# A change to a kernel

A Trainium2 kernel in raw Bass. Each change is traced through the code before it is run; then its result is given, and at the end why.

## The inputs

From the reference program:

~~~python
kernel_name = 'mk_prb_d1_jaxref_r8_b5fa3d'
~~~

The reference program's inputs, by name, type and shape:

~~~text
L0_attn_x: float32 [16, 256, 256]
L0_attn_gamma: float32 [256]
L0_attn_beta: float32 [256]
L0_attn_W1: float32 [128, 256]
L0_attn_b1: float32 [128]
L0_attn_W2: float32 [64, 128]
L0_attn_b2: float32 [64]
L0_attn_W3: float32 [1, 64]
L0_attn_b3: float32 [1]
L0_attn_Wqkv: float32 [192, 256]
L0_attn_bqkv: float32 [192]
L0_attn_Wout: float32 [256, 64]
L0_attn_bout: float32 [256]
L0_ffn_router: float32 [256, 8]
L0_ffn_w_up_gate: float32 [8, 256, 352]
L0_ffn_w_down: float32 [8, 176, 256]
L0_ffn_shared_w_up_gate: float32 [256, 1408]
L0_ffn_shared_w_down: float32 [704, 256]
~~~

## The kernel

This version passes the check below. Parts that the changes do not touch are left out, as marked.

~~~python
import concourse.bass as bass
from concourse import mybir
from contextlib import ExitStack
def lsn_attention_moe_block(
    nc: bass.Bass,
    x_d: bass.AP,
    gamma_d: bass.AP,
    beta_d: bass.AP,
    w1t_d: bass.AP,
    b1_d: bass.AP,
    w2t_d: bass.AP,
    b2_d: bass.AP,
# ... lines 13 to 24 left out
):
# ... lines 26 to 30 left out
    AX = mybir.AxisListType.X
    ds = bass.ds
    P = 128
    NB, S, D = x_d.shape
    DC = D // P
    NT = NB * S // P
    HALVES = S // P
    F1, G2 = w2t_d.shape
    KD = woutt_d.shape[0]
    HEADS, HD = 32, KD // 32
    TOPK = max(1, int(S * 0.1))
    ROUNDS = (TOPK + 7) // 8
    EPS = 1e-5
    SCALE = float(HD) ** -0.5
    E = router_d.shape[1]
    TOKENS = NB * S
    CAP = -(-TOKENS * 2 * 5 // (E * 4))
    SLOTS = E * CAP
    I = wdn_d.shape[1]
# ... lines 50 to 54 left out
    UNIT = 4
    STEP_ROWS = 2 * UNIT
    STEPS = P // STEP_ROWS
    BSTEPS = HALVES * STEPS
    R1 = 4
    R2 = 4
    NPE = CAP // P
# ... lines 62 to 67 left out
    kv_dram = nc.dram_tensor("kv_rows", (TOKENS, 2 * KD), f32, kind="Internal").ap()
    slot_dram = nc.dram_tensor("slot_inputs", (SLOTS, D), f32, kind="Internal").ap()
    yslot_dram = nc.dram_tensor("slot_outputs", (SLOTS, D), f32, kind="Internal").ap()
    ctx = ExitStack()
    with ctx:
# ... lines 73 to 78 left out
        qao = sb("qao", [P, NT, KD])
        w1t = sb("w1t", [P, DC, F1])
        wqkvt = sb("wqkvt", [P, DC, 3 * KD])
        router = sb("router", [P, DC, E])
# ... lines 83 to 89 left out
        bqkv = sb("bqkv", [P, 3 * KD])
# ... lines 91 to 93 left out
        ones = sb("ones", [P, P])
        iota8 = sb("iota8", [P, E])
        batch_row = sb("batch_row", [P, NB])
        route_w = sb("route_w", [P, NT, 2])
        slot_get = sb("slot_get", [P, NT, 2], u32)
        slot_put = sb("slot_put", [P, NT * 2], u32)
        ARENA = 31392
        arena = sb("arena", [P, ARENA])
        arena_at = nc.sbuf_base - 4 * ARENA
        taken = [0]
        def halves(name, n, *dims):
            pair = []
            for half in ("high", "low"):
                pair.append(nc.alloc_sbuf_tensor_at(f"{name}_{half}", [P, *dims], f32r, offset=arena_at + 4 * taken[0]))
                part(n)
            return pair
        def part(n, *dims):
            at = taken[0]
            taken[0] = at + n
            assert taken[0] <= ARENA
            view = arena[:, at:at + n]
            if len(dims) == 1:
                return view.rearrange("p (a b) -> p a b", a=dims[0])
            if len(dims) == 2:
                return view.rearrange("p (a b c) -> p a b c", a=dims[0], b=dims[1])
            return view
        hneg = part(TOKENS)
        hb = part(TOKENS)
        rows_base = taken[0]
        r1 = part(R1 * STEP_ROWS * S, R1, STEP_ROWS)
        r2 = part(R2 * 2 * 512, R2)
        attn_base = taken[0]
        kvg = part(2 * TOPK * 2 * KD, 2, TOPK)
        prod = part(TOPK * KD, TOPK)
        sc = part(TOPK * HEADS, TOPK)
        pv = part(TOPK * KD, TOPK)
        z0 = part(S)
        z1 = part(S)
        pair_end = taken[0]
        top8 = sb("top8", [P, ROUNDS, 8])
        idx8 = sb("idx8", [P, ROUNDS, 8], u32)
        gidx = sb("gidx", [P, 2, ROUNDS * 8], u32)
        smax = sb("smax", [P, HEADS])
        sden = sb("sden", [P, HEADS])
        srec = sb("srec", [P, HEADS])
        aosum = sb("aosum", [P, KD])
        taken[0] = rows_base
        xn1s = part(HALVES * D, HALVES)
# ... lines 142 to 153 stand in the diff
        logits = part(NT * E, NT)
        best = part(NT * E, NT)
        besti = part(NT * E, NT).bitcast(u32)
        expert = part(NT * 2, NT)
        dlog = part(NT)
        edlog = part(NT)
        eden = part(NT)
        hot = [part(NT * E, NT) for _ in range(2)]
        hots = part(NT * E, NT)
        filled = part(NT * E, NT)
        base = part(NT * E, NT)
        hotpos = [part(NT * E, NT) for _ in range(2)]
        pos = part(NT * 2, NT)
        posc = part(NT * 2, NT)
        slotf = part(NT * 2, NT)
        over = part(NT * 2, NT)
        valid = part(NT * 2, NT)
        assert taken[0] <= attn_base + 2 * TOPK * 2 * KD
        taken[0] = 0
        xe = [part(2 * D, 2) for _ in range(GPE)]
        wug = part(DC * 2 * I, DC)
        wdn = part(2 * D, 2)
        wug_r, wdn_r = [], []
        for i in range(2):
            wug_r.append(halves(f"wug{i}", DC * 2 * I, DC, 2 * I))
            wdn_r.append(halves(f"wdn{i}", 2 * D, 2, D))
            if i == 0:
                assert taken[0] <= 2 * TOKENS
        xTe_r = [halves(f"xTe{i}", DC * 256, DC, 256) for i in range(2)]
        sge = [part(2 * 256, 2) for _ in range(2)]
        hTe_r = [halves(f"hTe{i}", 2 * 256, 2, 256) for i in range(2)]
        oute = [part(2 * D, 2) for _ in range(2)]
        experts_end = taken[0]
        swug = part(DC * 2 * J, DC)
        swdn = part((JC + 1) * D, JC + 1)
        assert taken[0] <= attn_base
        taken[0] = attn_base
# ... lines 191 to 193 left out
        taken[0] = 0
# ... lines 195 to 199 left out
        aos = part(CT * KD, CT)
        assert taken[0] <= experts_end
# ... lines 202 to 204 left out
        ps = ctx.enter_context(nc.psum_tensor("ps", [P, 8, 512], f32))
        ps_t1 = ps[:, 0, :].rearrange("p (c s) -> p c s", c=DC)
        ps_t2 = ps[:, 1, :].rearrange("p (c s) -> p c s", c=DC)
        ps_h = ps[:, 2, 0:S]
        ps_qkv = ps[:, 3, :].rearrange("p (h n) -> p h n", h=HALVES)
        ps_logit = ps[:, 4, 0:HALVES * E].rearrange("p (h n) -> p h n", h=HALVES)
        ps_before = ps[:, 7, 0:NT * E].rearrange("p (t e) -> p t e", e=E)
        ps_count = ps[:, 7, NT * E:2 * NT * E].rearrange("p (t e) -> p t e", e=E)
# ... lines 213 to 219 left out
        def ps_sim(h):
            return ps[:, 6 + h, 0:S]
# ... lines 222 to 234 left out
        ln_step = [sem(f"ln{r + 1}_step") for r in range(2)]
# ... lines 236 to 244 left out
        qkv_ready = sem("qkv_ready")
        qkv_saved = sem("qkv_saved")
        kv_stored = sem("kv_stored")
        staged = sem("staged")
        xT1_kept = sem("xT1_kept")
        slots_zeroed = sem("slots_zeroed")
        route_step = sem("route_step")
        hot_ready = sem("hot_ready")
        dlog_ready = sem("dlog_ready")
        exp_routed = sem("exp_routed")
        counts_ready = sem("counts_ready")
        route_done = sem("route_done")
# ... lines 257 to 305 left out
        START = 1
        started = [*ln_step, logits_ready, logits_saved, t1_ready, t2_ready, xT1s_ready, xn2T_ready, h_saved, qkv_ready, qkv_saved, kv_stored,
# ... lines 308 to 310 left out
        LN = [4 * HALVES + 1, 3 * HALVES + 1]
# ... lines 312 to 314 left out
        GROUPS = STEPS // 2
        def dve_rows(s):
            return 6 if s % STEPS < 4 else 5
        passed = {name: sem(f"{name}_passed") for name in ("dve", "pe", "pool")}
        def wait_alone(eng, name, what, value):
            eng.wait_ge(what, value)
            eng.sem_inc(passed[name], 1)
# ... lines 322 to 332 left out
        def _(sp):
# ... lines 334 to 336 left out
            for s in started:
                sp.sem_inc(s, START)
# ... lines 339 to 362 left out
            def store_batch(b):
                sp.dma_start(zv[:, ds(b, 1), :].rearrange("p k n -> p (k n)"), zeros).then_inc(slots_zeroed, 16)
                sp.wait_ge(qkv_saved, START + b * 2 + 2)
                sp.dma_start(kv_dram[ds(b * S, S), :].rearrange("(h p) n -> p h n", p=P), kvs)\
                  .then_inc(kv_stored, 16)
# ... lines 368 to 373 left out
            sp.wait_ge(route_done, 1)
            sp.wait_ge(ln_step[0], START + NB * LN[0])
            def stage(b):
                sp.dma_start(xstage[:, :, :], xn1[:, ds(b * HALVES, HALVES), :]).then_inc(staged, 16)
                sp.dma_start(istage[:, :], slot_put[:, ds(b * (HALVES * 2), HALVES * 2)]).then_inc(staged, 16)
# ... lines 379 to 384 left out
            def expert_rows(dram, j, g):
                return dram[ds((j * 2 + g // GPE) * CAP, CAP), :].rearrange("(p n) d -> p n d", p=P)[:, 2 * (g % GPE):2 * (g % GPE) + 2, :]
# ... lines 387 to 414 left out
            sp.dma_start(swdn[0:KD, JC, :], woutt_d).then_inc(shared_loaded, 16)
            sp.dma_start(swdn[KD:KD + TAIL, JC, :], swdn_d[JC * P:J, :]).then_inc(shared_loaded, 16)
            expert_pair(0, True, False)
            with sp.Fori(1, E // 2 - 1) as j:
                expert_pair(j, False, False)
            expert_pair(E // 2 - 1, False, True)
            for g in (GB - 2, GB - 1):
                store_group(E // 2 - 1, g)
            sp.wait_ge(xt_done, GB * (E // 2))
# ... lines 424 to 434 left out
        def _(pool):
# ... lines 436 to 439 left out
            nc.gpsimd.memset(ones[:, :], 1.0).then_inc(made, 1)
            nc.gpsimd.memset(neg_half, -0.5).then_inc(made, 1)
            pool.wait_ge(made, 6)
            nc.gpsimd.affine_select(out=ident[:, :], in_=ident[:, :], compare_op=ALU.not_equal, fill=1.0, base=0,
                                    pattern=[[-1, P]], channel_multiplier=1).then_inc(made, 1)
            nc.gpsimd.affine_select(out=earlier[:, :], in_=earlier[:, :], compare_op=ALU.is_gt, fill=0.0, base=0,
                                    pattern=[[1, P]], channel_multiplier=-1).then_inc(made, 1)
            nc.gpsimd.iota(iota8[:, :], pattern=[[1, E]], base=0, channel_multiplier=0,
                           allow_small_or_imprecise_dtypes=True).then_inc(made, 1)
            nc.gpsimd.iota(batch_row[:, :], pattern=[[S, NB]], base=0, channel_multiplier=0,
                           allow_small_or_imprecise_dtypes=True).then_inc(made, 1)
            def inverse_root(b, r):
                pool.wait_ge(ln_step[r], START + b * LN[r] + (2 * HALVES + 1))
                nc.gpsimd.tensor_tensor(rstd[:, r, :], veps[:, r, :], neg_half, ALU.pow).then_inc(rstd_ready[r], 1)
# ... lines 454 to 458 left out
            pool.wait_ge(kv_stored, START + 16 * NB)
            pool.wait_ge(slots_zeroed, 16 * NB)
            def scatter_tile(b, h):
                if h == 0:
                    wait_alone(pool, "pool", staged, b * 32 + 32)
                for k in range(2):
                    pool.indirect_dma_start(
                        out=slot_dram, out_offset=bass.IndirectOffsetOnAxis(ap=istage[:, 2 * h + k:2 * h + k + 1], axis=0),
                        in_=xstage[:, h, :], in_offset=None, bounds_check=SLOTS - 1, oob_is_err=False).then_inc(scattered, 16)
            def gather_tile(t, h, first):
                wait_alone(pool, "pool", sim_copied, t + 1)
                nc.gpsimd.affine_select(out=z0, in_=z0, compare_op=ALU.not_equal, fill=0.0, base=P * h,
                                        pattern=[[-1, S]], channel_multiplier=1).then_inc(diag_cleared, 1)
# ... lines 472 to 482 left out
                nc.gpsimd.tensor_tensor(prod, kvg[:, h, :, 0:KD],
                                        qao[:, ds(t, 1), :].to_broadcast([P, TOPK, KD]), ALU.mult)\
# ... lines 485 to 494 left out
            def split(parts, high_done, low_done, before):
                for i, (w, high, low) in enumerate(parts):
                    nc.gpsimd.tensor_copy(high, w).then_inc(high_done, 1)
                    wait_alone(pool, "pool", high_done, before + (i + 1))
                    nc.gpsimd.tensor_tensor(low, w, high.bitcast(f32), ALU.subtract).then_inc(low_done, 1)
                    wait_alone(pool, "pool", low_done, before + (i + 1))
            with pool.Fori(2, E // 2) as j:
# ... lines 502 to 513 left out
            with pool.Fori(0, NCH) as c:
# ... lines 515 to 517 left out
                nc.gpsimd.tensor_tensor(xT_r[1][:, :, :], xT1[:, :, ds(c * (CT * P), CT * P)], xT_r[0][:, :, :].bitcast(f32),
                                        ALU.subtract).then_inc(xT_split, 1)
                pool.wait_ge(down_done, GB * (E // 2))
                pool.wait_ge(y_stored[0], 16 * GB // 2 * (E // 2))
                pool.wait_ge(y_stored[1], 16 * GB // 2 * (E // 2))
# ... lines 523 to 525 left out
                nc.gpsimd.tensor_copy(ysidx[:, :, :], slot_get[:, ds(c * CT, CT), :]).then_inc(ysidx_ready, 1)
# ... lines 527 to 533 left out
                nc.gpsimd.tensor_tensor(resid, resid, xn1[:, ds(c * CT, CT), :], ALU.add).then_inc(resid_ready, 1)
                pool.wait_ge(resid_ready, c * 2 + 1)
                nc.gpsimd.tensor_tensor(resid, resid, bout[:, :].unsqueeze(1).to_broadcast([P, CT, D]), ALU.add)\
                    .then_inc(resid_ready, 1)
        @block.tensor
        def _(pe):
            pe.wait_ge(consts_loaded, CONSTS)
            pe.wait_ge(made, 10)
            def transpose_first(b):
                pe.wait_ge(ln_step[0], START + b * LN[0] + (LN[0] - HALVES))
# ... lines 544 to 556 left out
            def transpose_second(b):
                pe.wait_ge(ln_step[1], START + b * LN[1] + LN[1])
# ... lines 559 to 563 left out
            def project(b):
# ... lines 565 to 570 left out
                for h in range(HALVES):
                    for c in range(DC):
                        last = nc.tensor.matmul(ps_qkv[:, h, 0:3 * KD], xn2T[:, c, h * P:(h + 1) * P], wqkvt[:, c, :],
                                                start=(c == 0), stop=(c == DC - 1))
                last.then_inc(qkv_ready, 1)
            transpose_first(0)
            router_logits(0)
            with pe.Fori(0, NB - 1) as b:
                transpose_first(b + 1)
                transpose_second(b)
                router_logits(b + 1)
                project(b)
            transpose_second(NB - 1)
            project(NB - 1)
            pe.wait_ge(h_saved, START + 2 * NB)
            pe.wait_ge(qkv_saved, START + 2 * NB)
            def count_choices():
                pe.wait_ge(hot_ready, 1)
                hv = hots.rearrange("p t e -> p (t e)")
                nc.tensor.matmul(ps[:, 7, 0:NT * E], earlier[:, :], hv, start=True, stop=True)
                nc.tensor.matmul(ps[:, 7, NT * E:2 * NT * E], ones[:, :], hv, start=True, stop=True).then_inc(counts_ready, 1)
            def layer2(b, s, first):
                pe.wait_ge(r1_dve, b * BSTEPS + (s + 1))
                pe.wait_ge(r1_act, b * BSTEPS + (s + 1))
                if not (first and s < PS2):
                    pe.wait_ge(r2_done, b * BSTEPS + (ps2_before(s) + 1))
                for u in range(2):
                    for v in range(2):
                        last = nc.tensor.matmul(ps_l2(s)[v * G2:(v + 1) * G2, u, :], w2t[:, :],
                                                r1[:, s % R1, 4 * u + 2 * v:4 * u + 2 * v + 2, :], start=True, stop=True)
                last.then_inc(l2_done, 1)
            def layer3(steps, s):
                pe.wait_ge(r2_done, steps)
                q, h = s % STEPS // 2, s // STEPS
                for a in range(2):
                    for c in range(4):
                        at = 32 - (UNIT * q + a)
                        last = nc.tensor.matmul(ps_sim(h)[32 * c:32 * c + 32, :], w3win[:, at:at + 32],
                                                r2[:, (s - 1 + c // 2) % R2, 512 * (c % 2) + a * S:512 * (c % 2) + (a + 1) * S],
                                                start=(q == 0 and a == 0), stop=(q == GROUPS - 1 and a == 1))
                last.then_inc(l3_done, 1)
# ... lines 612 to 618 stand in the diff
                    if s == 1 and not first:
                        layer3(b * BSTEPS, BSTEPS - 1)
                    elif s % 2 == 1 and s > 1:
                        if s % STEPS == 3 and not first:
                            pe.wait_ge(sim_copied, b * HALVES + (s // STEPS - 1))
                        layer3(b * BSTEPS + (s - 1), s - 2)
            pair_batch(0, True)
            with pe.Fori(1, NB) as b:
                pair_batch(b, False)
            layer3(NB * BSTEPS, BSTEPS - 1)
            def products(to, weights, moving, first, last_one):
                for i, (a, b) in enumerate(((0, 0), (0, 1), (1, 0))):
                    mm = nc.tensor.matmul(to, weights[a], moving[b], start=(first and i == 0), stop=(last_one and i == 2))
                return mm
            def transpose_slots(j, g, first):
                if first and g < 2:
                    pe.wait_ge(sim_copied, NT - 1 + g)
                else:
                    pe.wait_ge(xt_low, j * GB + (g - 1))
                pe.wait_ge(xe_loaded[g % GPE], j * 32 + (g // GPE + 1) * 16)
                for n in range(2):
                    for c in range(DC):
                        last = nc.tensor.transpose(ps_xt(g)[:, c, n * P:(n + 1) * P],
                                                   xe[g % GPE][:, n, c * P:(c + 1) * P], ident[:, :])
                last.then_inc(xt_done, 1)
            def gate_up(j, g, first):
                i = g // GPE
                if g % GPE == 0:
                    pe.wait_ge(we_low, j * 6 + (3 * i + 3))
                pe.wait_ge(xt_low, j * GB + (g + 1))
                if not (first and g < 2):
                    pe.wait_ge(mul_done, j * GB + (g - 1))
                for to, col, w in ((ps_gate(g), 0, IM), (ps_up(g), IM, IM), (ps_tail(g), 2 * IM, 2 * TAIL)):
                    for c in range(DC):
# ... lines 653 to 674 left out
            with pe.Fori(1, E // 2) as j:
                expert_pair(j, False)
            down(E // 2 - 1, GB - 1, False)
            pe.wait_ge(shared_split, 4)
            pe.wait_ge(down_copied, GB * (E // 2))
            with pe.Fori(0, NCH) as c:
                pe.wait_ge(xT_split, c * 2 + 2)
                for m in range(JC + 1):
                    if m == JC:
                        pe.wait_ge(ao_fetched, c + 1)
                        wait_alone(pe, "pe", aoT_low, START + c)
                        for n in range(CT):
                            last = nc.tensor.transpose(ps[0:KD, 4, n * P:(n + 1) * P], aos[:, n, :], ident[:, :])
# ... lines 688 to 690 left out
                    for bank, at in ((2 * (m % 2), m * P), (2 * (m % 2) + 1, (JC + m) * P)) if m < JC else ((5, 2 * JC * P),):
                        for k in range(DC):
                            last = products(ps[:, bank, :], [w[:, k, at:at + P] for w in swug_r], [x[:, k, :] for x in xT_r],
# ... lines 694 to 701 left out
                pe.wait_ge(comb_step, START + c * CS)
                pe.wait_ge(slow_done, c * (JC + 1) + (JC - 1))
                for n in (0, 2):
                    down(n, range(JC - 1))
                pe.wait_ge(slow_done, c * (JC + 1) + JC)
                for n in (0, 2):
                    down(n, (JC - 1,))
                pe.wait_ge(slow_done, (c + 1) * (JC + 1))
                pe.wait_ge(aoT_low, START + c + 1)
                for n in (0, 2):
                    down(n, (JC,))
                for n in (1, 3):
                    down(n, range(JC + 1))
        def step_rows(s):
            return [32 * (2 * (s % 2) + k // UNIT) + UNIT * (s % STEPS // 2) + k % UNIT for k in range(STEP_ROWS)]
        @block.scalar
        def _(act):
            act.wait_ge(consts_loaded, CONSTS)
            def keep_first(b):
                act.wait_ge(t1_ready, START + b + 1)
                act.wait_ge(logits_ready, START + b)
                nc.scalar.activation(xT1s, ps_t1, ACT.Copy).then_inc(xT1s_ready, 1)
                nc.scalar.activation(xT1[:, :, ds(b * S, S)], ps_t1, ACT.Copy).then_inc(xT1_kept, 1)
            def keep_second(b):
                act.wait_ge(t2_ready, START + b + 1)
                act.wait_ge(qkv_ready, START + b)
                for c in range(DC):
                    nc.scalar.activation(xn2T[:, c, :], ps_t2[:, c, :], ACT.Identity, scale=gamma[:, c:c + 1],
                                         bias=beta[:, c:c + 1]).then_inc(xn2T_ready, 1)
                act.wait_ge(h_ready, b + 1)
                nc.scalar.activation(hneg[:, ds(b * S, S)], ps_h, ACT.Copy, scale=-1.0).then_inc(h_saved, 1)
                nc.scalar.activation(hb[:, ds(b * S, S)], ps_h, ACT.Identity, bias=b1[:, 0:1]).then_inc(h_saved, 1)
            keep_first(0)
            with act.Fori(0, NB - 1) as b:
# ... lines 736 to 743 stand in the diff
                if not (first and s < R1):
                    act.wait_ge(l2_done, b * BSTEPS + (s - R1 + 1))
                rows = step_rows(s)
                for k in range(dve_rows(s), STEP_ROWS):
                    at = b * S + ((s // STEPS) * P + rows[k])
                    last = nc.scalar.activation(r1[:, s % R1, k, :], hneg[:, ds(b * S, S)], ACT.Relu, bias=hb[:, ds(at, 1)])
# ... lines 750 to 755 stand in the diff
            def copy_sim(t, h, first):
                act.wait_ge(l3_done, t * GROUPS + GROUPS)
                if not first:
                    act.wait_ge(topk_step, t * TS)
                nc.scalar.activation(z0, ps_sim(h), ACT.Identity, bias=b3[:, 0:1]).then_inc(sim_copied, 1)
            def exp_scores(t):
                act.wait_ge(attn_step, t * AS + 3)
                nc.scalar.activation(sc, sc, ACT.Exp, scale=SCALE).then_inc(exp_ready, 1)
            def pair_batch(b, first):
# ... lines 765 to 771 stand in the diff
                        copy_sim(b * HALVES + (h - 1), 1 - h, first)
                    if not (first and s == 0):
                        relu2(b * BSTEPS + s, (s - 1) % BSTEPS, None if first and s - 1 < R2 else b * (BSTEPS // 2) + ((s - 1) // 2 - 1))
                    if s % STEPS == 10 and not first:
                        exp_scores(b * HALVES + (h - 2))
            pair_batch(0, True)
            with act.Fori(1, NB) as b:
                pair_batch(b, False)
            relu2(NB * BSTEPS, BSTEPS - 1, NB * (BSTEPS // 2) - 2)
            act.wait_ge(r1_dve, NB * BSTEPS)
            def weights_high(e):
                act.wait_ge(we_loaded, (e + 1) * 48)
                if e >= 2:
                    act.wait_ge(down_done, (e - 1) * GPE)
                for w, high, low in expert_weights(e % 2):
                    nc.scalar.activation(high, w, ACT.Copy).then_inc(we_high, 1)
            def slots_high(j, g, first):
                act.wait_ge(xt_done, j * GB + (g + 1))
                if not (first and g < 2):
                    act.wait_ge(gu_done, j * GB + (g - 1))
                nc.scalar.activation(xTe_r[g % 2][0][:, :, :], ps_xt(g), ACT.Copy).then_inc(xt_high, 1)
            def copy_down(j, g, first):
                act.wait_ge(down_done, j * GB + (g + 1))
                if not (first and g < 2):
                    act.wait_ge(y_stored[g % 2], j * (GB // 2 * 16) + g // 2 * 16)
                nc.scalar.activation(oute[g % 2], ps_down(g), ACT.Copy).then_inc(down_copied, 1)
            def expert_pair(j, peeled):
                first = peeled and j == 0
                if not first:
                    slots_high(j, 0, first)
                for g in range(GB):
                    if g < GB - 1 and not (first and g == 0):
                        slots_high(j, g + 1, first)
# ... lines 805 to 820 left out
                        exp_scores(NT - 1)
            weights_high(0)
            copy_sim(NT - 1, 1, False)
            for g in range(2):
                slots_high(0, g, True)
            exp_scores(NT - 2)
            for j in range(2):
                expert_pair(j, True)
            with act.Fori(2, E // 2) as j:
                expert_pair(j, False)
            copy_down(E // 2 - 1, GB - 1, False)
            act.wait_ge(down_done, GB * (E // 2))
            with act.Fori(0, NCH) as c:
                def high(m):
                    rows = slice(0, P) if m < JC else slice(KD, KD + TAIL)
                    act.wait_ge(smul_done, c * (JC + 1) + (m + 1))
                    nc.scalar.activation(hTs_r[0][rows, m, :], sgs[m % 2][rows], ACT.Copy).then_inc(shigh_done, 1)
                act.wait_ge(sdown_done, START + c * CT)
                for m in range(JC + 1):
                    if m == JC:
                        act.wait_ge(aoT_done, START + c + 1)
                        nc.scalar.activation(hTs_r[0][0:KD, JC, :], ps[0:KD, 4, :], ACT.Copy).then_inc(aoT_high, 1)
                    act.wait_ge(sgu_done, START + c * (JC + 1) + (m + 1))
                    if m >= 2:
                        act.wait_ge(slow_done, c * (JC + 1) + (m - 1))
                    if m < JC:
                        nc.scalar.activation(sgs[m % 2], ps[:, 2 * (m % 2), :], ACT.Silu).then_inc(ssilu_done, 1)
                    else:
                        nc.scalar.activation(sgs[m % 2][KD:KD + TAIL], ps[0:TAIL, 5, :], ACT.Silu).then_inc(ssilu_done, 1)
                    if m:
                        high(m - 1)
                high(JC)
        @block.vector
# ... lines 854 to 871 stand in the diff
                for h in range(HALVES):
                    nc.vector.tensor_scalar((xn2s if r else xn1s)[:, h, :], tokens(b, h), mv[:, r, h, 0:1],
                                            rstd[:, r, h:h + 1], ALU.subtract, ALU.mult).then_inc(ln_step[r], 1)
            def normalize_in_place(b):
                for h in range(HALVES):
                    nc.vector.tensor_scalar(tokens(b, h), tokens(b, h), mv[:, 0, h, 0:1], rstd[:, 0, h:h + 1],
                                            ALU.subtract, ALU.mult).then_inc(ln_step[0], 1)
            def save_logits(b):
                dve.wait_ge(logits_ready, START + b + 1)
                nc.vector.tensor_copy(logits[:, ds(b * HALVES, HALVES), :], ps_logit).then_inc(logits_saved, 1)
            def save_projections(b):
                dve.wait_ge(qkv_ready, START + b + 1)
                nc.vector.tensor_tensor(qao[:, ds(b * HALVES, HALVES), :], ps_qkv[:, :, 0:KD],
                                        bqkv[:, 0:KD].unsqueeze(1).to_broadcast([P, HALVES, KD]), ALU.add).then_inc(qkv_saved, 1)
                dve.wait_ge(kv_stored, START + b * 16)
                nc.vector.tensor_tensor(kvs, ps_qkv[:, :, KD:3 * KD],
# ... lines 888 to 900 stand in the diff
                normalize_in_place(b + 1)
            both_layernorms(0)
            dve.wait_ge(consts_loaded, CONSTS)
# ... lines 904 to 910 stand in the diff
            save_projections(NB - 1)
            steps = [0]
            def link(ins):
# ... lines 914 to 963 stand in the diff
                if not (first and s < R1):
                    dve.wait_ge(l2_done, b * BSTEPS + (s - R1 + 1))
            def relu1_rows(b, s, ks):
                rows = step_rows(s)
                for k in ks:
                    at = b * S + ((s // STEPS) * P + rows[k])
                    row = nc.vector.tensor_scalar(r1[:, s % R1, k, :], hneg[:, ds(b * S, S)], hb[:, ds(at, 1)], 0.0, ALU.add, ALU.max)
                    if k == dve_rows(s) - 1:
                        row.then_inc(r1_dve, 1)
            zs = [z0, z1, z0, z1]
            def topk_max(t, r):
                if r == 0:
                    wait_alone(dve, "dve", diag_cleared, t + 1)
                else:
                    wait_alone(dve, "dve", topk_step, t * TS + 3 * r)
                nc.vector.max(top8[:, r, :], zs[r]).then_inc(topk_step, 1)
            def topk_find(t, r):
                wait_alone(dve, "dve", topk_step, t * TS + (3 * r + 1))
                if r < ROUNDS - 1:
                    nc.vector.match_replace(zs[r + 1], top8[:, r, :], zs[r], LOWEST).then_inc(topk_step, 1)
                nc.vector.max_index(idx8[:, r, :], top8[:, r, :], zs[r]).then_inc(topk_step, 1)
            def topk_rows(t, h, b, r):
                dve.wait_ge(topk_step, t * TS + min(3 * r + 3, TS))
                nc.vector.tensor_scalar(gidx[:, h, 8 * r:8 * r + 8], idx8[:, r, :], batch_row[:, ds(b, 1)], None, ALU.add)\
                    .then_inc(idx_ready, 1)
            def attention(t, h, a):
                n = t * AS
                if a == 0:
                    dve.wait_ge(prod_ready, t + 1)
                    nc.vector.tensor_tensor(sc.rearrange("p r h -> p (r h)"),
                                            prod.rearrange("p r (h d) -> p (r h) d", d=2)[:, :, 0],
                                            prod.rearrange("p r (h d) -> p (r h) d", d=2)[:, :, 1], ALU.add).then_inc(attn_step, 1)
                elif a == 1:
                    dve.wait_ge(attn_step, n + 1)
                    nc.vector.tensor_reduce(smax[:, :], sc.rearrange("p r h -> p h r"), AX, ALU.max).then_inc(attn_step, 1)
                elif a == 2:
                    dve.wait_ge(attn_step, n + 2)
                    nc.vector.tensor_tensor(sc, sc, smax[:, :].unsqueeze(1).to_broadcast([P, TOPK, HEADS]), ALU.subtract)\
                        .then_inc(attn_step, 1)
                elif a == 3:
                    dve.wait_ge(exp_ready, t + 1)
                    nc.vector.tensor_reduce(sden[:, :], sc.rearrange("p r h -> p h r"), AX, ALU.add).then_inc(attn_step, 1)
                elif a == 4:
                    dve.wait_ge(attn_step, n + 4)
                    nc.vector.reciprocal(srec[:, :], sden[:, :]).then_inc(attn_step, 1)
                elif a == 5:
                    nc.vector.tensor_tensor(pv.rearrange("p r (h d) -> p r h d", d=2),
                                            kvg[:, h, :, KD:2 * KD].rearrange("p r (h d) -> p r h d", d=2),
                                            sc.unsqueeze(3).to_broadcast([P, TOPK, HEADS, 2]), ALU.mult).then_inc(attn_step, 1)
                elif a == 6:
                    dve.wait_ge(attn_step, n + 6)
                    nc.vector.tensor_reduce(aosum[:, :], pv.rearrange("p r k -> p k r"), AX, ALU.add).then_inc(attn_step, 1)
                elif a == 7:
                    dve.wait_ge(attn_step, n + 7)
                    nc.vector.tensor_tensor(qao[:, ds(t, 1), :].rearrange("p o (h d) -> p (o h) d", d=2),
                                            aosum[:, :].rearrange("p (h d) -> p h d", d=2),
                                            srec[:, :].unsqueeze(2).to_broadcast([P, HEADS, 2]), ALU.mult).then_inc(attn_step, 1)
            AT = {7: (0,), 8: (1,), 9: (2,), 13: (3,), 14: (4, 5), 15: (6, 7)}
            TOP = 6
            def pair_batch(b, first):
                for s in range(BSTEPS):
                    h, s16 = s // STEPS, s % STEPS
                    r = s16 - TOP
# ... lines 1027 to 1036 stand in the diff
                        topk_max(prev, r)
                    if topk and r:
                        topk_rows(prev, 1 - h, prev_b, r - 1)
                    for a in () if first else AT.get(s16, ()):
                        attention(b * HALVES + (h - 2), h, a)
                    relu1_rows(b, s, range(2, n))
                    if topk and r < ROUNDS:
                        topk_find(prev, r)
            pair_batch(0, True)
            with dve.Fori(1, NB) as b:
                pair_batch(b, False)
            def weights_low(e):
                for i, (w, high, low) in enumerate(expert_weights(e % 2)):
                    dve.wait_ge(we_high, 3 * e + (i + 1))
                    nc.vector.tensor_tensor(low, w, high.bitcast(f32), ALU.subtract).then_inc(we_low, 1)
            def slots_low(j, g):
                dve.wait_ge(xt_high, j * GB + (g + 1))
                nc.vector.tensor_tensor(xTe_r[g % 2][1][:, :, :], ps_xt(g), xTe_r[g % 2][0][:, :, :].bitcast(f32), ALU.subtract)\
                    .then_inc(xt_low, 1)
            def gate_times_up(j, g):
                dve.wait_ge(silu_done, j * GB + (g + 1))
                for (rows, h, high, low), up in zip(expert_activations(g), (ps_up(g), ps_tail(g)[TAIL:2 * TAIL])):
                    last = nc.vector.tensor_tensor(h, h, up, ALU.mult)
                last.then_inc(mul_done, 1)
            def activations_low(j, g):
                dve.wait_ge(h_high, j * GB + (g + 1))
                for rows, h, high, low in expert_activations(g):
                    last = nc.vector.tensor_tensor(low, h, high.bitcast(f32), ALU.subtract)
                last.then_inc(h_low, 1)
            EAT = [{4: (3, 4), 5: (5,), 6: (6,), 7: (7,)}, {2: (0,), 3: (1,), 4: (2,), 6: (3,), 7: (4, 5), 8: (6,), 9: (7,)}]
            def expert_pair(j, peeled):
                first = peeled and j == 0
                if not first:
                    slots_low(j, 0)
# ... lines 1071 to 1090 left out
            with dve.Fori(2, E // 2) as j:
                expert_pair(j, False)
            with dve.Fori(0, NCH) as c:
                def low(m):
                    rows = slice(0, P) if m < JC else slice(KD, KD + TAIL)
                    dve.wait_ge(shigh_done, c * (JC + 1) + (m + 1))
                    nc.vector.tensor_tensor(hTs_r[1][rows, m, :], sgs[m % 2][rows], hTs_r[0][rows, m, :].bitcast(f32), ALU.subtract)\
                        .then_inc(slow_done, 1)
                dve.wait_ge(sdown_done, START + c * CT)
                for m in range(JC + 1):
                    if m == JC:
                        dve.wait_ge(aoT_high, c + 1)
                        nc.vector.tensor_tensor(hTs_r[1][0:KD, JC, :], ps[0:KD, 4, :], hTs_r[0][0:KD, JC, :].bitcast(f32), ALU.subtract)\
                            .then_inc(aoT_low, 1)
                    dve.wait_ge(ssilu_done, c * (JC + 1) + (m + 1))
                    rows, bank = (slice(0, P), 2 * (m % 2) + 1) if m < JC else (slice(KD, KD + TAIL), 5)
                    nc.vector.tensor_tensor(sgs[m % 2][rows], sgs[m % 2][rows], ps[rows, bank, :], ALU.mult)\
# ... lines 1108 to 1113 left out
                for n in range(CT):
                    dve.wait_ge(sdown_done, START + c * CT + (n // 2 + 3))
                    nc.vector.scalar_tensor_tensor(fin[:, n, :], ys[:, n, 0, :], route_w[:, ds(c * CT + n, 1), 0:1].rearrange("p a b -> p (a b)"),
                                                   ps[:, 6 + n // 2, (n % 2) * D:(n % 2 + 1) * D], ALU.mult, ALU.add)\
                        .then_inc(comb_step, 1)
                for n in range(CT):
                    dve.wait_ge(comb_step, START + c * CS + (n + 1))
                    nc.vector.scalar_tensor_tensor(fin[:, n, :], ys[:, n, 1, :], route_w[:, ds(c * CT + n, 1), 1:2].rearrange("p a b -> p (a b)"),
                                                   fin[:, n, :], ALU.mult, ALU.add).then_inc(comb_step, 1)
                dve.wait_ge(resid_ready, c * 2 + 2)
                for n in range(CT):
                    dve.wait_ge(comb_step, START + c * CS + (CT + n + 1))
                    nc.vector.tensor_tensor(fin[:, n, :], fin[:, n, :], resid[:, n, :], ALU.add).then_inc(comb_step, 1)
# ... lines 1127 to 1158 left out
~~~

## The check

Each version is built for the chip and then run in the instruction-level simulator with its race detector on. The run must end, and the outputs must be finite and agree with the reference within bounds. A version can fail by a data race, a semaphore race, a deadlock, NaN or inf, wrong values, a read of memory that it has not written, or a refusal by the build. The simulator fills memory that was never written with NaN and refuses most reads of bytes that still belong to an earlier tile.

## Change 1, to the kernel above

~~~diff
--- before.py
+++ after.py
@@ -142,12 +142,13 @@
         xn2s = part(HALVES * D, HALVES)
         xT1s = part(DC * S, DC)
         xn2T = part(DC * S, DC)
-        kvs = part(HALVES * 2 * KD, HALVES)
         stats = part(2 * HALVES * 6, 2, HALVES)
         mv = part(2 * HALVES * 2, 2, HALVES)
         veps = part(2 * HALVES, 2)
         rstd = part(2 * HALVES, 2)
         neg_half = part(HALVES)
+        taken[0] = rows_base + R1 * STEP_ROWS * S
+        kvs = part(HALVES * 2 * KD, HALVES)
         zeros = part(SLOTS // P * D // NB)
         assert taken[0] <= attn_base
         taken[0] = attn_base + TOPK * 2 * KD
@@ -612,7 +613,7 @@
             def pair_batch(b, first):
                 for s in range(BSTEPS):
                     layer2(b, s, first)
-                    if first and s == 8:
+                    if first and s == 12:
                         count_choices()
                     if first and s == STEPS:
                         pe.wait_ge(route_done, 1)
@@ -736,8 +737,7 @@
                 keep_first(b + 1)
                 keep_second(b)
             keep_second(NB - 1)
-            act.wait_ge(slots_zeroed, 16 * NB)
-            act.wait_ge(kv_stored, START + 16 * NB)
+            act.wait_ge(qkv_ready, START + NB)
             act.wait_ge(h_saved, START + 2 * NB)
             act.wait_ge(xT1_kept, START + NB)
             def relu1(b, s, first):
@@ -750,6 +750,9 @@
                 last.then_inc(r1_act, 1)
             def relu2(steps, s, wait_group):
                 act.wait_ge(l2_done, steps)
+                if wait_group is None and s == 0:
+                    act.wait_ge(slots_zeroed, 16 * NB)
+                    act.wait_ge(kv_stored, START + 16 * NB)
                 if wait_group is not None:
                     act.wait_ge(l3_done, wait_group)
                 nc.scalar.activation(r2[:, s % R2, :].rearrange("p (u n) -> p u n", u=2), ps_l2(s), ACT.Relu, bias=b2[:, 0:1]).then_inc(r2_done, 1)
@@ -765,7 +768,7 @@
                 for s in range(BSTEPS):
                     h = s // STEPS
                     relu1(b, s, first)
-                    if first and s == 8:
+                    if first and s == 9:
                         act.wait_ge(dlog_ready, 1)
                         nc.scalar.activation(edlog, dlog, ACT.Exp).then_inc(exp_routed, 1)
                     if s % STEPS == 3 and not (first and h == 0):
@@ -854,18 +857,20 @@
         def _(dve):
             def tokens(b, h):
                 return xn1[:, ds(b * HALVES + h, 1), :].rearrange("p o d -> p (o d)")
-            def statistics(b, r):
-                at = START + b * LN[r]
-                dve.wait_ge(ln_step[r], at)
-                if r:
-                    dve.wait_ge(ln_step[0], START + (b + 1) * LN[0])
+            def statistics(*which):
+                for b, r in which:
+                    dve.wait_ge(ln_step[r], START + b * LN[r])
+                    if r:
+                        dve.wait_ge(ln_step[0], START + (b + 1) * LN[0])
+                    for h in range(HALVES):
+                        nc.vector.bn_stats(stats[:, r, h, :], tokens(b, h)).then_inc(ln_step[r], 1)
                 for h in range(HALVES):
-                    nc.vector.bn_stats(stats[:, r, h, :], tokens(b, h)).then_inc(ln_step[r], 1)
-                for h in range(HALVES):
-                    wait_alone(dve, "dve", ln_step[r], at + (HALVES + h))
-                    nc.vector.bn_aggr(mv[:, r, h, :], stats[:, r, h, :]).then_inc(ln_step[r], 1)
-                dve.wait_ge(ln_step[r], at + 2 * HALVES)
-                nc.vector.tensor_scalar(veps[:, r, :], mv[:, r, :, 1], EPS, None, ALU.add).then_inc(ln_step[r], 1)
+                    for b, r in which:
+                        wait_alone(dve, "dve", ln_step[r], START + b * LN[r] + (HALVES + h))
+                        nc.vector.bn_aggr(mv[:, r, h, :], stats[:, r, h, :]).then_inc(ln_step[r], 1)
+                for b, r in which:
+                    dve.wait_ge(ln_step[r], START + b * LN[r] + 2 * HALVES)
+                    nc.vector.tensor_scalar(veps[:, r, :], mv[:, r, :, 1], EPS, None, ALU.add).then_inc(ln_step[r], 1)
             def normalize(b, r):
                 dve.wait_ge(rstd_ready[r], b + 1)
                 dve.wait_ge(t2_ready if r else t1_ready, START + b)
@@ -888,13 +893,12 @@
                                         bqkv[:, KD:3 * KD].unsqueeze(1).to_broadcast([P, HALVES, 2 * KD]), ALU.add)\
                     .then_inc(qkv_saved, 1)
             dve.wait_ge(x_loaded, 16)
-            statistics(0, 0)
+            statistics((0, 0))
             normalize(0, 0)
             normalize_in_place(0)
             def both_layernorms(b):
                 dve.wait_ge(x_loaded, b * 16 + 32)
-                statistics(b + 1, 0)
-                statistics(b, 1)
+                statistics((b + 1, 0), (b, 1))
                 normalize(b + 1, 0)
                 normalize(b, 1)
                 save_logits(b)
@@ -904,7 +908,7 @@
             with dve.Fori(1, NB - 1) as b:
                 both_layernorms(b)
                 save_projections(b - 1)
-            statistics(NB - 1, 1)
+            statistics((NB - 1, 1))
             normalize(NB - 1, 1)
             save_logits(NB - 1)
             save_projections(NB - 2)
@@ -914,50 +918,56 @@
                 steps[0] += 1
                 ins.then_inc(route_step, 1)
                 dve.wait_ge(route_step, steps[0])
-            def route_choose():
-                for t in range(NT):
-                    nc.vector.max(best[:, t, :], logits[:, t, :]).then_inc(route_step, 1)
-                steps[0] = NT
-                dve.wait_ge(route_step, NT)
-                link(nc.vector.tensor_tensor(dlog.rearrange("p (t o) -> p t o", o=1), best[:, :, 1:2], best[:, :, 0:1], ALU.subtract))
-                dve.sem_inc(dlog_ready, 1)
-                for t in range(NT):
-                    nc.vector.max_index(besti[:, t, :], best[:, t, :], logits[:, t, :]).then_inc(route_step, 1)
-                steps[0] += NT
-                dve.wait_ge(route_step, steps[0])
-                link(nc.vector.tensor_copy(expert, besti[:, :, 0:2]))
-                for k in range(2):
-                    link(nc.vector.tensor_tensor(hot[k], iota8[:, :].unsqueeze(1).to_broadcast([P, NT, E]),
-                                                 expert[:, :, k:k + 1].to_broadcast([P, NT, E]), ALU.is_equal))
-                nc.vector.tensor_tensor(hots, hot[0], hot[1], ALU.add).then_inc(hot_ready, 1)
-            def route_place():
-                dve.wait_ge(exp_routed, 1)
-                link(nc.vector.tensor_scalar(eden, edlog, 1.0, None, ALU.add))
+            ROUTED = NT // 4
+            def route(s):
+                if 2 <= s < 6:
+                    for t in range((s - 2) * ROUTED, (s - 1) * ROUTED):
+                        nc.vector.max(best[:, t, :], logits[:, t, :]).then_inc(route_step, 1)
+                        steps[0] += 1
+                if s == 6:
+                    dve.wait_ge(route_step, steps[0])
+                    link(nc.vector.tensor_tensor(dlog.rearrange("p (t o) -> p t o", o=1), best[:, :, 1:2], best[:, :, 0:1], ALU.subtract))
+                    dve.sem_inc(dlog_ready, 1)
+                if 6 <= s < 10:
+                    for t in range((s - 6) * ROUTED, (s - 5) * ROUTED):
+                        nc.vector.max_index(besti[:, t, :], best[:, t, :], logits[:, t, :]).then_inc(route_step, 1)
+                        steps[0] += 1
+                if s == 10:
+                    dve.wait_ge(route_step, steps[0])
+                    link(nc.vector.tensor_copy(expert, besti[:, :, 0:2]))
+                    for k in range(2):
+                        link(nc.vector.tensor_tensor(hot[k], iota8[:, :].unsqueeze(1).to_broadcast([P, NT, E]),
+                                                     expert[:, :, k:k + 1].to_broadcast([P, NT, E]), ALU.is_equal))
+                    nc.vector.tensor_tensor(hots, hot[0], hot[1], ALU.add).then_inc(hot_ready, 1)
                 w0 = route_w[:, :, 0:1].rearrange("p t o -> p (t o)")
                 w1 = route_w[:, :, 1:2].rearrange("p t o -> p (t o)")
-                link(nc.vector.reciprocal(w0, eden))
-                link(nc.vector.tensor_tensor(w1, w0, edlog, ALU.mult))
-                dve.wait_ge(counts_ready, 1)
-                for e in range(E):
-                    link(nc.vector.tensor_tensor_scan(filled[:, :, e], ones[:, 0:NT], ps_count[:, :, e], 0.0, ALU.mult, ALU.add))
-                link(nc.vector.tensor_tensor(base, filled, ps_count, ALU.subtract))
-                link(nc.vector.tensor_tensor(base, base, ps_before, ALU.add))
-                for k in range(2):
-                    link(nc.vector.tensor_tensor(hotpos[k], hot[k], base, ALU.mult))
-                    link(nc.vector.tensor_reduce(pos[:, :, k], hotpos[k], AX, ALU.add))
-                link(nc.vector.tensor_scalar(posc, pos, float(CAP - 1), None, ALU.min))
-                link(nc.vector.tensor_scalar(valid, pos, float(CAP), None, ALU.is_lt))
-                link(nc.vector.tensor_scalar(over, pos, float(CAP), float(2 * SLOTS), ALU.is_ge, ALU.mult))
-                link(nc.vector.scalar_tensor_tensor(slotf, expert, float(CAP), posc, ALU.mult, ALU.add))
-                link(nc.vector.tensor_copy(slot_get[:, :, :], slotf))
-                link(nc.vector.tensor_tensor(slot_put[:, :].rearrange("p (t k) -> p t k", k=2), slotf, over, ALU.add))
-                link(nc.vector.tensor_tensor(route_w[:, :, :], route_w[:, :, :], valid, ALU.mult))
-                dve.sem_inc(route_done, 1)
+                if s == 11:
+                    dve.wait_ge(exp_routed, 1)
+                    link(nc.vector.tensor_scalar(eden, edlog, 1.0, None, ALU.add))
+                    link(nc.vector.reciprocal(w0, eden))
+                    link(nc.vector.tensor_tensor(w1, w0, edlog, ALU.mult))
+                if s == 13:
+                    dve.wait_ge(counts_ready, 1)
+                    for e in range(E):
+                        link(nc.vector.tensor_tensor_scan(filled[:, :, e], ones[:, 0:NT], ps_count[:, :, e], 0.0, ALU.mult, ALU.add))
+                if s == 14:
+                    link(nc.vector.tensor_tensor(base, filled, ps_count, ALU.subtract))
+                    link(nc.vector.tensor_tensor(base, base, ps_before, ALU.add))
+                    for k in range(2):
+                        link(nc.vector.tensor_tensor(hotpos[k], hot[k], base, ALU.mult))
+                        link(nc.vector.tensor_reduce(pos[:, :, k], hotpos[k], AX, ALU.add))
+                if s == 15:
+                    link(nc.vector.tensor_scalar(posc, pos, float(CAP - 1), None, ALU.min))
+                    link(nc.vector.tensor_scalar(valid, pos, float(CAP), None, ALU.is_lt))
+                    link(nc.vector.tensor_scalar(over, pos, float(CAP), float(2 * SLOTS), ALU.is_ge, ALU.mult))
+                    link(nc.vector.scalar_tensor_tensor(slotf, expert, float(CAP), posc, ALU.mult, ALU.add))
+                    link(nc.vector.tensor_copy(slot_get[:, :, :], slotf))
+                    link(nc.vector.tensor_tensor(slot_put[:, :].rearrange("p (t k) -> p t k", k=2), slotf, over, ALU.add))
+                    link(nc.vector.tensor_tensor(route_w[:, :, :], route_w[:, :, :], valid, ALU.mult))
+                    dve.sem_inc(route_done, 1)
             dve.wait_ge(made, 10)
             dve.wait_ge(qkv_saved, START + 2 * NB)
             dve.wait_ge(logits_saved, START + NB)
-            dve.wait_ge(slots_zeroed, 16 * NB)
-            dve.wait_ge(kv_stored, START + 16 * NB)
             dve.wait_ge(h_saved, START + 2 * NB)
             dve.wait_ge(xT1_kept, START + NB)
             def relu1_begin(b, s, first):
@@ -1027,10 +1037,8 @@
                     topk = 0 <= r <= ROUNDS and not (first and h == 0)
                     prev, prev_b = b * HALVES + (h - 1), b if h else b - 1
                     n = dve_rows(s)
-                    if first and s == 4:
-                        route_choose()
-                    if first and s == 10:
-                        route_place()
+                    if first and s < STEPS:
+                        route(s)
                     relu1_begin(b, s, first)
                     relu1_rows(b, s, range(2))
                     if topk and r < ROUNDS:
~~~

### Trace

1. The hunks, in order.
- Arena: `kvs` and `zeros` move from the overlay after `xn2T` to `rows_base + R1 * STEP_ROWS * S`, the start of `r2`. `stats`, `mv`, `veps`, `rstd`, `neg_half` slide down.
- PE: `count_choices()` moves from s == 8 to s == 12 (bank 7, `hot_ready`, `counts_ready`).
- ACT prologue: the `slots_zeroed` and `kv_stored` waits become `qkv_ready, START + NB`.
- ACT `relu2`: those two waits appear when `wait_group is None and s == 0`.
- ACT: the `edlog` exp moves from s == 8 to s == 9.
- DVE: `statistics` takes several (b, r) pairs and interleaves them; its call sites change.
- DVE: `route_choose` and `route_place` become `route(s)`, spread over s = 2..15; the DVE prologue loses `slots_zeroed` and `kv_stored`; `pair_batch` calls `route(s)`.

2. Sizes. `ps_t1` splits 512 columns into DC by S, and x uses D = DC * 128. S = 256, D = 256, KD = 64, TOPK = 25, NB = 16 and E = 8 reproduce ARENA: 4096 + 4096 + 8192 + 4096 + 6400 + 1600 + 800 + 1600 + 512 = 31392. So NT = 32, CAP = 1280, SLOTS = 10240. The `r1` region takes offsets 0..8191 from `rows_base`, and `r2` takes 8192..12287.

3. New layout. `xn1s` 0..511, `xn2s` 512..1023, `xT1s` 1024..1535, `xn2T` 1536..2047, then 24 + 8 + 4 + 4 + 2 floats end at 2090. `kvs` is 8192..8447. `zeros` is 10240/128*256/16 = 1280 floats, ending at 9728. The bound `attn_base` is 12288, so the assert holds. `kvs` and `zeros` no longer touch `r1`. They overlap `r2` slot 0 (8192..9215) and slot 1 (9216..10239).

4. Can ACT overwrite `kvs` or `zeros` while SP's DMAs still read them? The printed writer of `r2` is `relu2`. Its first call in the peeled batch is at s = 1, with arguments (1, 0, None), since `first and s - 1 < R2`. The condition is true, so ACT waits for `slots_zeroed` 256 and `kv_stored` 257 before the activation. The second call has s == 1 and follows on the same queue. The waits are for full totals of all DMAs, and the Trainium skill's DMA page says the full increment means the data has landed. At b >= 1 `wait_group` is an expression, never None. This closes at `act.wait_ge(kv_stored, START + 16 * NB)`.

5. Can those waits hang? The stores need `qkv_saved` from DVE, up to START + 2*NB, which DVE produces before its pair phase. The last `kvs` write needs `kv_stored, START + (NB-1) * 16`. None of this needs an `r2` result, and the waits stood earlier in the old ACT stream. No cycle.

6. ACT writes to `r1` now wait less. At s = 0 `dve_rows` is 6, so ACT writes k = 6, 7, offsets 1536..2047, which is `xn2T`. Its last reader is `project(NB - 1)`, whose final matmul does `last.then_inc(qkv_ready, 1)`, making START + NB. The skill's TensorE page says matmuls complete in program order, so every earlier read of `xn2T` and `xT1s` is finished too. At s = 4 dve_rows is 5 and k = 5 covers 1280..1535, in `xT1s`, read by `router_logits` before that matmul. In slot 1 ACT starts at 2048 + 1280 = 3328 or later, beyond 2090. Closed.

7. DVE writes to `r1`: slot 0, k = 0..5 covers 0..1535, holding `xn1s`, `xn2s` and `xT1s`. DVE waits `qkv_saved, START + 2 * NB`, which follows `qkv_ready`, plus `xT1_kept` and `h_saved` for ACT's writes. Slot 1, k = 0 covers 2048..2303, holding `stats` through `neg_half`. Pool's last reads of `veps` and `neg_half` finish with `rstd_ready[r]`, waited in `normalize`. DVE's last reads of `mv` and `rstd` in `normalize(NB-1, 1)` increment `ln_step[1]`, on which `transpose_second` waits, and the chain returns through `qkv_saved`. No DMA source remains in `r1`, so the removed DVE waits guarded only the moved buffers. DVE's own rewrite of `kvs` keeps `dve.wait_ge(kv_stored, START + b * 16)`.

8. `statistics((b+1, 0), (b, 1))`. LN = [9, 7]. With b = 0: `ln_step[0]` must be 1 + 9 = 10; two bn_stats make 12. Then `ln_step[1]` must be 1, and `ln_step[0]` >= 10 again, already observed, so later increments cannot falsely release it. Two bn_stats make `ln_step[1]` 3. Aggregates: h = 0 waits 12 and 3, h = 1 waits 13 and 4. After them the values are 14 and 5, exactly START + b*LN + 2*HALVES, and the veps ops wait for these. They make 15 and 6, which are Pool's START + b*LN + 5. `normalize` adds 2 each and in-place adds 2: 19 = 1 + 2*9 and 8 = 1 + 7. Middle b = 7: bases 1 + 72 and 1 + 49, same increments. The last second-norm call, b = 15, starts at 1 + 105 and needs `ln_step[0]` 145, the total after batch 15.

9. Is a buffer reused too soon by the interleaving? `stats`, `mv`, `veps` are split by r. The base wait proves that the preceding normalise read `mv`. `tokens(b, h)` for r = 1 was normalised in place, and the `ln_step[0]` wait covers it. Pool needs both veps results in some order; DVE emits both before waiting for either `rstd_ready`. Closed in either Pool order.

10. `route(s)` counts. ROUTED = 8. s = 2..5 issue max for t = 0..31, giving 32 increments. s = 6 waits 32, covering `best`, then link makes 33 and `dlog_ready` is signalled. s = 6..9 issue max_index for t = 0..31, giving 65. s = 10 waits 65 before copying `besti`; the copy and two hot links make 68. `hots` signals `hot_ready`. Each later link waits for its own count. No tile is skipped, as 32 is divisible by 4.

11. Dependencies inside the split. `eden`, `w0`, `w1` run at s = 11 after `exp_routed`. `filled` at 13, `base`, `hotpos`, `pos` at 14, and `slotf`, `slot_put`, `route_w` at 15 each follow linked producers. `expert` is linked at 10. All scratch stays in the second half of `kvg`. That half is used for h = 1, whose sim is copied only in the next batch, after route_done; the first gather uses the other half.

12. Do the new positions deadlock? ACT's exp follows `relu1(9)`, which needs `l2_done` 6, and needs `dlog_ready` from DVE s = 6, which needs only l2_done up to the preceding rows. DVE s = 11 waits for that exp. PE layer2(9) may wait for ACT, but ACT's wait was already supplied by DVE s = 6. PE finishes layer2(12), whose r1 inputs come from DVE and ACT at s = 12, and then waits `hot_ready`, given at s = 10. DVE needs `counts_ready` only at s = 13. The edge runs forward: DVE 12 → PE 12 → DVE 13.

13. Bank 7: could counts collide with `ps_sim(1)`? Layer3 uses h = s // STEPS = 0, bank 6, until its argument reaches 17, and PE waits `route_done` at s == STEPS. DVE's last PSUM read is at s = 14, before `route_done` at 15. The definition of `ps_l2` is left out, but no bank assignment changes. The two count matmuls start separate columns and do not accumulate again, so clearing bits in bank 7 loses nothing.

14. Operands: moved ops keep their engines, dtypes and shapes. `kvs` and `zeros` are ordinary arena views. The `zeros` memset is left out, but uses the same name and its new bytes are disjoint from live overlays until `relu2`.

15. Weighing. No fault survives. The riskiest new access is ACT's first `r2` write over `kvs` and `zeros`, closed by the `slots_zeroed` and `kv_stored` waits within `relu2`. Next is ACT's `r1` write over `xn2T`, closed by `act.wait_ge(qkv_ready, START + NB)`. The forecast is a pass, with leftover doubt in the omitted Pool and SP lines.

Verdict before the run: it passes the check (chance of passing: 88 in 100).

### Result

The version passed the check.

## Why change 1 passed

A near version failed with a data race:

~~~text
RaceCondition: Single-core race (core 0)
WRITE(arena) without proper synchronization with prior op READ(arena) which is PE instruction #285, but this WRITE is only synchronized with PE instructions through #284.
Prior Instruction I-1348 :  PE Matmult wait:S[qkv_saved]>=31 out=[dt.float32@ps_set+1536:[[4096, 128], [1, 192]]] in=[dt.float32@wqkvt_set:[[384, 128], [1, 192]], dt.float32@arena_set+9728:[[31392, 128], [1, 128]]] start_tensor_calc=True stop_tensor_calc=False tile_size=(128, 128) tile_position=(0, 0) 
[cut]
~~~

From that version to this one:

~~~diff
--- before.py
+++ after.py
@@ -738,4 +738,5 @@
                 keep_second(b)
             keep_second(NB - 1)
+            act.wait_ge(qkv_ready, START + NB)
             act.wait_ge(h_saved, START + 2 * NB)
             act.wait_ge(xT1_kept, START + NB)
~~~

The easiest place to break is ACT's first `r1` write. In the first batch `if not (first and s < R1)` skips the `l2_done` wait at s = 0, and `dve_rows(0)` is 6. ACT therefore writes rows 6 and 7, arena elements 9728..10239, which is exactly `xn2T`. `project(NB - 1)` on PE may still be reading it.

Before the change, `kv_stored, START + 16 * NB` ordered this indirectly: the last store follows `qkv_saved`, which follows `qkv_ready`. The change moves that wait into `relu2`, after the first `relu1`. The remaining `h_saved` and `xT1_kept` waits count ACT's own work, which reaches PE only through signals such as `h_ready`, `t1_ready`, `t2_ready` and the earlier counts of `qkv_ready`, none of which covers the last projection's `ps_qkv` matmuls.

The near version lacks only `act.wait_ge(qkv_ready, START + NB)`. Its message names a PE matmul reading `arena_set+9728` into `ps_set+1536`, with `qkv_saved` at 31: the first `ps_qkv` matmul of the last `project`. The writer is not named, but the one line that differs is on ACT's queue, and ACT's row k = 6 at s = 0 is its first write there; DVE's rows in slot 0 end at 9727, and DVE waits on `qkv_saved`.

The deciding rule comes from the code and message: when one engine overwrites what another engine reads, the overwrite must be ordered, directly or through other signals, behind a signal that shows the last read complete. `last.then_inc(qkv_ready, 1)` is that signal, and the skill's TensorE page says matmuls complete in program order. The `r2` overlap with `kvs` and `zeros` is held by the two full-count waits in `relu2`.

On a chip. No chip run of this version is shown, and a pass in the simulator leaves that open.

The trace in hindsight. The forecast was right. Step 6 decided it: it placed ACT's rows 6 and 7 on `xn2T` and closed the hazard with the `qkv_ready` wait, the one line that the near version lacks. The message confirms the sizes in step 2: an arena row of 31392, 384 for `wqkvt`, 192 output columns, and 8192 + 1536 = 9728 for `xn2T`. The wait at 31 fits NB = 16. Steps 13 and 14 left the definition of `ps_l2` and the memset of `zeros` open, both in omitted lines; the pass settles these for the simulator.

To carry over. When a wait on a DMA is moved later because its buffers moved, check which other reads it ordered indirectly. Here PE's last read of `xn2T` had to be ordered before ACT's first overwrite, and the `qkv_ready` wait does that.
